# A change to a kernel

A Trainium2 kernel in raw Bass. Each change is traced through the code before it is run; then its result is given, and at the end why.

## The inputs

From the reference program:

~~~python
kernel_name = 'mk_xattn_seq_d1_seqx_r2_4a6faf'
~~~

The reference program's inputs, by name, type and shape:

~~~text
x: float32 [2, 2048, 512]
ctx_1024: float32 [2, 77, 512]
L0_xattn_enc_in_w: float32 [1536, 512]
L0_xattn_enc_in_b: float32 [1536]
L0_xattn_enc_out_w: float32 [512, 512]
L0_xattn_enc_out_b: float32 [512]
L0_xattn_enc_ff1_w: float32 [2048, 512]
L0_xattn_enc_ff1_b: float32 [2048]
L0_xattn_enc_ff2_w: float32 [512, 2048]
L0_xattn_enc_ff2_b: float32 [512]
L0_xattn_enc_n1_s: float32 [512]
L0_xattn_enc_n1_b: float32 [512]
L0_xattn_enc_n2_s: float32 [512]
L0_xattn_enc_n2_b: float32 [512]
L0_xattn_enc_rel: float32 [256, 16]
L0_xattn_dec_sa_in_w: float32 [1536, 512]
L0_xattn_dec_sa_in_b: float32 [1536]
L0_xattn_dec_sa_out_w: float32 [512, 512]
L0_xattn_dec_sa_out_b: float32 [512]
L0_xattn_dec_ca_in_w: float32 [1536, 512]
L0_xattn_dec_ca_in_b: float32 [1536]
L0_xattn_dec_ca_out_w: float32 [512, 512]
L0_xattn_dec_ca_out_b: float32 [512]
L0_xattn_dec_ff1_w: float32 [2048, 512]
L0_xattn_dec_ff1_b: float32 [2048]
L0_xattn_dec_ff2_w: float32 [512, 2048]
L0_xattn_dec_ff2_b: float32 [512]
L0_xattn_dec_n1_s: float32 [512]
L0_xattn_dec_n1_b: float32 [512]
L0_xattn_dec_n2_s: float32 [512]
L0_xattn_dec_n2_b: float32 [512]
L0_xattn_dec_n3_s: float32 [512]
L0_xattn_dec_n3_b: float32 [512]
L0_xattn_dec_rel_self: float32 [256, 16]
L0_xattn_dec_rel_cross: float32 [256, 16]
~~~

## The kernel

This version passes the check below. Parts that the changes do not touch are left out, as marked.

~~~python
from contextlib import ExitStack
import concourse.bass as bass
from concourse import mybir
F32 = mybir.dt.float32
F32R = mybir.dt.float32r
ALU = mybir.AluOpType
ACT = mybir.ActivationFunctionType
AX_X = mybir.AxisListType.X
P = 128
B, T, S, D, H, DFF = 2, 2048, 77, 512, 16, 2048
HD = D // H
KC = D // P
FC = DFF // P
TOK = B * T
GW = 512
NG = TOK // GW
GB = T // GW
TT = GW // P
HC = P // HD
NPAIR = H // 2
KB = T // P
SP = S + 1
VW = HD + 1
QK = 3 * HD + 1
SCALE = float(HD) ** -0.5
# ... lines 26 to 28 left out
SE = B * S
class Core:
    def __init__(self, nc):
        self.nc = nc
        self.scopes = []
# ... lines 34 to 36 left out
    def __exit__(self, *e):
        memory, block, sems = self.scopes.pop()
        block.close()
        if sems:
            with self.nc.Block() as clearing:
                @clearing.sync
                def _(sp):
                    for sem in sems:
                        sp.sem_clear(sem)
        memory.close()
    def sb(self, name, shape, dt=F32):
        return self.scopes[-1][0].enter_context(self.nc.sbuf_tensor(name, shape, dt))
    def ps(self, name, shape):
        return self.scopes[-1][0].enter_context(self.nc.psum_tensor(name, shape, F32))
    def sem(self, name):
        self.scopes[-1][2].append(self.scopes[-1][0].enter_context(self.nc.semaphore(name)))
        return self.scopes[-1][2][-1]
    def sems(self, prefix, names):
        return {n: self.sem(f"{prefix}_{n}") for n in names.split()}
    def block(self):
        return self.scopes[-1][1].enter_context(self.nc.Block())
def raw(ap):
    return ap.bitcast(F32)
def product(pe, out, terms):
    n = 3 * len(terms)
    k = 0
    for (sh, sl), (mh, ml) in terms:
        for s, m in ((sh, mh), (sh, ml), (sl, mh)):
            last = pe.matmul(out, s, m, start=(k == 0), stop=(k == n - 1))
            k += 1
    return last
def waits(engine, sem, value):
    if not (isinstance(value, int) and value <= 0):
        engine.wait_ge(sem, value)
def encoder(k, io, dr, ident, weights):
    nc = k.nc
    with k:
# ... lines 74 to 78 left out
        cols = k.sb("enc_cols", [P, io["enc_cols"].shape[1]])
        vrow = k.sb("enc_vrow", [S, 2, D])
        bias = k.sb("enc_bias", [S, HC, KC, S])
# ... lines 82 to 84 left out
        ones = k.sb("enc_ones", [P, P])
# ... lines 86 to 122 left out
        def _(sp):
# ... lines 124 to 131 left out
            W = 5 * GL
# ... lines 133 to 252 left out
        def _(dve):
# ... lines 254 to 266 left out
            for n, (kind, m) in enumerate(UNITS):
# ... lines 268 to 308 left out
                    dve.tensor_reduce(den[:], sc[:], AX_X, ALU.add).then_inc(s["sum"], 1)
# ... lines 310 to 328 left out
                elif kind == "ff2":
                    ready(n)
                    dve.scalar_tensor_tensor(mem[:, m, :], out[:, 0:SE], cols[:, BF2 + m:BF2 + m + 1], x1[:, m, :],
                                             ALU.add, ALU.add).then_inc(s["mem"], 1)
                elif kind == "ck":
                    ready(n)
                    bk = cols[:, BCK + m:BCK + m + 1]
                    dve.tensor_scalar(sq[:, m, :], out[:, 0:SE], bk, SCALE, ALU.add, ALU.mult).then_inc(s["cs"], 1)
# ... lines 337 to 340 left out
                else:
                    ready(n)
                    if m == 0:
                        dve.memset(cv[:, :, :, HD:VW], 1.0).then_inc(s["one"], 1)
                    dve.wait_ge(s["one"], 1)
                    dve.tensor_tensor(cv[:, m, :, 0:HD], out[0:S, :].rearrange("p (h d) -> p h d", h=H),
                                      vrow[:, 1, :].rearrange("p (h d) -> p h d", h=H), ALU.add).then_inc(s["cv"], 1)
class SplitWeights:
    def __init__(self, k, name, jobs, step):
        self.jobs, self.step = jobs, step
        self.stage = k.sb(f"{name}_stage", [P, 2, step])
        self.s = k.sems(name, "in0 in1 hi lo")
    def load(self, sp, n):
        if n >= 2:
            sp.wait_ge(self.s["lo"], n - 1)
        sp.dma_start(self.stage[:, n % 2, :], self.jobs[n][0]).then_inc(self.s[f"in{n % 2}"], 16)
    def split(self, eng, n):
        _, hi, lo = self.jobs[n]
        eng.wait_ge(self.s[f"in{n % 2}"], 16 * (n // 2 + 1))
        eng.tensor_copy(hi, self.stage[:, n % 2, :]).then_inc(self.s["hi"], 1)
        eng.wait_ge(self.s["hi"], n + 1)
        eng.tensor_tensor(lo, self.stage[:, n % 2, :], raw(hi), ALU.subtract).then_inc(self.s["lo"], 1)
    def run(self, pool):
        for n in range(len(self.jobs)):
            self.load(pool, n)
            if n:
                self.split(pool, n - 1)
        self.split(pool, len(self.jobs) - 1)
class Norm:
    def __init__(self, k, name, sb_cols, ident):
        self.ident, self.cols = ident, sb_cols
# ... lines 372 to 377 left out
        self.hi = k.sb(f"{name}_hi", [P, 2, KC, GW], F32R)
        self.lo = k.sb(f"{name}_lo", [P, 2, KC, GW], F32R)
# ... lines 380 to 407 left out
    def transpose(self, pe, g, chunks=range(KC)):
        s = self.s
        if chunks[0] == 0:
            pe.wait_ge(s["normed"], TT * g + TT)
        for c in chunks:
            waits(pe, s["scaled"], KC * g + c)
            for i in range(TT):
                last = pe.transpose(self.tp[c % 2][:, i * P:(i + 1) * P], self.xn[:, i, c * P:(c + 1) * P], self.ident[:])
            last.then_inc(s["turned"], 1)
    def scale(self, act, g, par, used):
        s = self.s
        for c in range(KC):
            act.wait_ge(s["turned"], KC * g + c + 1)
            waits(act, s["low"], KC * g + c)
            act.activation(self.xf[:, c % 2, :], self.tp[c % 2][:], ACT.Identity, bias=self.cols[:, 1, c:c + 1],
                           scale=self.cols[:, 0, c:c + 1]).then_inc(s["scaled"], 1)
# ... lines 424 to 435 left out
    def pair(self, par, c, cols=slice(None)):
# ... lines 437 to 453 left out
    def cols(self, width):
        start = self.t * (self.unroll * width) + self.i * width
        return slice(start, start + width) if isinstance(start, int) else bass.ds(start, width)
def run(engine, count, slot, unroll=2, nbuf=2, tail=1):
    blocks = count // unroll
    for i in range(unroll):
        slot(Step(0, i, unroll, nbuf), tail * unroll)
    with engine.Fori(1, blocks - tail) as t:
        for i in range(unroll):
            slot(Step(t, i, unroll, nbuf), tail * unroll)
    for t in range(blocks - tail, blocks):
        for i in range(unroll):
            slot(Step(t, i, unroll, nbuf), count - 1 - t * unroll - i)
def decoder_qkv(k, io, dr, ident, w):
    nc = k.nc
    NM = 2 * KC + TT
    with k:
# ... lines 471 to 491 left out
            def slot(g, left):
                if left >= 2:
                    load_x(g + 2)
                for m in range(2 * KC):
                    sp.wait_ge(s["ev"], NM * g + m + 4)
                    c = m % KC
                    dst = dr["qk"][m // KC]
                    sp.dma_start(dst[:, c * P:(c + 1) * P, g.cols(GW)].rearrange("l p t -> p l t"),
                                 raw(qst[:, m % 4])).then_inc(s[f"q{m % 4}"], 16)
                sp.wait_ge(s["ev"], NM * g + NM + 3)
                sp.dma_start(dr["v"][:, :, g.cols(TT), :].rearrange("a p k e -> p a k e"),
                             vst[:, g.par].rearrange("p a k h e -> p a k (h e)")).then_inc(s[f"v{g.par}"], 16)
# ... lines 504 to 509 left out
        def _(pe):
# ... lines 511 to 513 left out
            def slot(g, left):
                norm.wait_ready(pe, g)
                for m in range(NM):
# ... lines 517 to 525 left out
                    mm = product(pe, ring[m % 4][:], terms)
# ... lines 527 to 529 left out
        def _(act):
# ... lines 531 to 533 left out
            def slot(g, left):
                if left:
                    norm.root(act, g + 1)
                for m in range(2 * KC):
                    if m == 4 and left:
                        norm.scale(act, g + 1, 1 - g.par, (s["mm"], NM * g))
                    act.wait_ge(s["mm"], NM * g + m + 1)
                    waits(act, s[f"q{m % 4}"], 16 * (2 * g + m // 4))
                    act.activation(qst[:, m % 4, 0, :], ring[m % 4][:], ACT.Identity,
                                   bias=bcol[:, m:m + 1]).then_inc(s["hi"], 1)
            run(act, NG, slot)
        @block.vector
        def _(dve):
# ... lines 547 to 552 left out
            def slot(g, left):
# ... lines 554 to 556 left out
                for m in range(NM):
# ... lines 558 to 560 left out
                    if m < 2 * KC:
                        dve.wait_ge(s["hi"], 2 * KC * g + m + 1)
                        dve.scalar_tensor_tensor(qst[:, m % 4, 1, :], out[:], bcol[:, m:m + 1],
                                                 raw(qst[:, m % 4, 0, :]), ALU.add, ALU.subtract).then_inc(s["ev"], 1)
                    else:
                        i = m - 2 * KC
                        dve.wait_ge(s["mm"], NM * g + m + 1)
                        if i == 0:
                            waits(dve, s[f"v{g.par}"], 16 * g.uses)
                        dve.tensor_tensor(vst[:, g.par, :, i, :, 0:HD], out[:].rearrange("p (a h d) -> p a h d", a=NPAIR, h=2),
                                          bvrow[:].rearrange("p (a h d) -> p a h d", a=NPAIR, h=2), ALU.add)\
                           .then_inc(s["ev"], 1)
# ... lines 573 to 590 stand in the diff
            if i >= 0:
                out.append((g, kb, i * P, min(2 * P, GW - i * P), 0))
            else:
                out.append((g, kb, 0, P if i == -1 else 0, P))
    return out
def self_max_steps():
    out = []
    for g in range(GB):
        steps = []
        for qb in range(TT * g, TT * (g + 1)):
            end, chunk = (qb + 1) * P, 0
            while end > 0:
                k0 = max(0, end - GW)
                steps.append((qb, k0, end - k0, chunk))
                end, chunk = k0, chunk + 1
# ... lines 606 to 625 left out
def self_attention(k, name, dr, ident, weights):
    nc = k.nc
    N = NPAIR * B
    units, msteps = self_units(), self_max_steps()
    NU, NM = len(units), len(msteps)
    opens = [min(u for u in range(NU) if units[u][0] == g) for g in range(GB)]
    ends = {max(u for u in range(NU) if units[u][0] == g): g for g in range(GB)}
    near = [u for u in range(NU) if units[u][3]]
    NB = len(near)
    turns = [a for a in range(NM) if msteps[a] is TURN]
    late = next(a for a in range(NM) if a not in turns and msteps[a][0] >= KB // 2)
# ... lines 637 to 647 stand in the diff
        j = 2 * u + h
# ... lines 649 to 654 stand in the diff
                yield n, v
            elif left:
                yield n + 1, v - NU
    def steps_at(n, u, left):
        steps = opening[u] if isinstance(n.n, int) and n.n == 0 else usual[u]
        return [(n + d if d else n, a) for d, a in steps if left >= d]
    with k:
        qs = [k.sb(f"{name}_q{i}", [QK, 2, T], F32R) for i in range(2)]
        ks = [k.sb(f"{name}_k{i}", [QK, 2, T], F32R) for i in range(2)]
# ... lines 664 to 678 stand in the diff
        @block.sync
        def _(sp):
            def load(n):
                pair, b = place(n)
                waits(sp, s["av"], NU * n - NU + 1)
                to = n.par
                heads = pair.cols(2)
                sp.dma_start(ub[to][:, :, 2 * P:GW], dr["sa_U"].ap()[heads].rearrange("h p j -> p h j")).then_inc(s[f"in{to}"], 16)
                for done, half in zip((s[f"in{to}"], s[f"rest{to}"]), halves):
                    tok = slice(b * T + half.start, b * T + half.stop)
                    for j in range(3):
                        for h in range(2):
                            for dst, src, parts in ((qs, dr["qk"][0], q_parts), (ks, dr["qk"][1], k_parts)):
                                row = src[parts[h][j], pair.cols(2 * HD), tok].rearrange("(h d) t -> h d t", d=HD)[h]
                                sp.dma_start(raw(dst[to][j * HD:(j + 1) * HD, h, half]), row).then_inc(done, 16)
                sp.dma_start(vs[to][:].rearrange("p k h e -> p k (h e)"),
                             dr["v"][pair.cols(1), :, b * KB:(b + 1) * KB, :].rearrange("a p k e -> (a p) k e"))\
                  .then_inc(s[f"rest{to}"], 16)
                sp.dma_start(tb[to][:], dr["sa_T"].ap()[heads].rearrange("h p j -> p h j")).then_inc(s[f"rest{to}"], 16)
# ... lines 698 to 740 stand in the diff
                    landed(pe, n, "in", 13)
# ... lines 742 to 757 stand in the diff
                if u in opens:
                    pe.wait_ge(s[f"row{g}"], 32 * n + 32)
                w = GW - c0
                for h in range(2):
                    waits(pe, s["exp"], 2 * NU * n + emptied(u, h) + 2)
# ... lines 763 to 781 stand in the diff
                    for i in range(2):
                        if ahead:
                            scores(*ahead[i])
# ... lines 785 to 817 stand in the diff
                dve.memset(raw(t[3 * HD:QK]), 1.0).then_inc(s["init"], 1)
# ... lines 819 to 833 stand in the diff
                    waits(dve, s["max"], GB * n)
                for h in range(2):
# ... lines 836 to 842 stand in the diff
                    else:
                        dve.tensor_reduce(to, tile, AX_X, ALU.max).then_inc(s["red"], 1)
                if a in last_of:
                    g = last_of.index(a)
                    dve.wait_ge(s["red"], 2 * NM * n + 2 * a + 3)
                    dve.tensor_reduce(rmax[:, g].rearrange("p (h b) -> p h b", h=2),
                                      part[:, :, g * TT:(g + 1) * TT, :], AX_X, ALU.max)\
                       .then_inc(s["max"], 1)
            def bias(n, u):
                w, t0 = units[u][3:]
                if w:
                    for h in range(2):
                        dve.wait_ge(s["scores"], 2 * NU * n + 2 * u + h + 1)
# ... lines 856 to 864 stand in the diff
                    for i in range(2):
                        if ahead:
# ... lines 867 to 873 stand in the diff
    NQ, NE = NG * KC, NG * TT
    W = HC * S
    QB, PB, YB = 3, 3, 4
    LEAD, LAG = 2, 5
    with k:
        qb = [k.sb(f"ca_q{i}", [P, 2, GW], F32R) for i in range(QB)]
        kd = [k.sb(f"ca_k{i}", [P, 2, KC, W], F32R) for i in range(B)]
# ... lines 881 to 884 left out
        inv = k.sb("ca_inv", [P, PB * TT, HC])
# ... lines 886 to 893 left out
        ov = k.ps("ca_o", [P, GW])
# ... lines 895 to 900 left out
        def chunk(q):
# ... lines 902 to 910 left out
        def _(sp):
            def load_q(q):
                g, m, _ = chunk(q)
# ... lines 914 to 973 left out
                    pool.tensor_tensor(y[:, e % YB], y[:, e % YB], brow[:], ALU.add).then_inc(s["added"], 1)
# ... lines 975 to 1002 left out
            def values(q):
                g, m, b = chunk(q)
                if q == 0:
                    pe.wait_ge(s["val"], 16 * B)
                pe.wait_ge(s["copied"], HC * (q + 1))
                waits(pe, s["low"], q)
                for j in range(HC):
                    last = pe.matmul(ov[j * HD:(j + 1) * HD, :], cv[:, b, m * HC + j, 0:HD], pt[:, q % 2, j, :],
                                     start=True, stop=True)
                last.then_inc(s["value"], 1)
# ... lines 1013 to 1040 left out
        def _(act):
            def exponent(n):
                act.wait_ge(s["shift"], n + 1)
                r, q = n % (PB * TT), n // TT
                waits(act, s["turned"], HC * (q - PB + 1))
                for j in range(HC):
                    last = act.activation(pq[:, r, j, :], sps[n % 3][:, j * S:(j + 1) * S], ACT.Exp,
                                          bias=ng[:, r, j:j + 1])
                last.then_inc(s["exp"], 1)
# ... lines 1050 to 1054 left out
            def high(q):
                g, m, _ = chunk(q)
# ... lines 1057 to 1070 left out
        def _(dve):
# ... lines 1072 to 1080 left out
                    dve.tensor_tensor(tile, tile, ub[:, n % TT, m * HC:(m + 1) * HC, :], ALU.add).then_inc(s["biased"], 1)
                    dve.wait_ge(s["biased"], nears(n))
                dve.tensor_reduce(ng[:, r], tile, AX_X, ALU.max, negate=True).then_inc(s["shift"], 1)
            def sums(n):
                r = n % (PB * TT)
                dve.wait_ge(s["exp"], n + 1)
                dve.tensor_reduce(den[:, r], pq[:, r], AX_X, ALU.add).then_inc(s["sum"], 1)
# ... lines 1088 to 1091 left out
            def low(q):
                g, m, _ = chunk(q)
# ... lines 1094 to 1099 left out
            for q in slots():
                if has(q - 2):
                    low(q - 2)
                for half in range(2):
# ... lines 1104 to 1107 left out
                    if has(n - 2, TT * NQ):
                        sums(n - 2)
                        sums(n - 1)
                        inverse(n - 2)
                    if half == 0 and has(q - LAG - 1, NE):
                        residual(q - LAG - 1)
            residual(NE - 1)
def attention_out(k, name, io, dr, ident, w, src, dst, wq):
    nc = k.nc
# ... lines 1117 to 1131 stand in the diff
            qst = k.sb(f"{name}o_qst", [P, KC, 2, GW], F32R)
            qps = [k.ps(f"{name}_qps{i}", [P, GW]) for i in range(2)]
            norm = Norm(k, f"{name}_ln", lncols, ident)
            sq = k.sems(f"{name}q", "mm hi ev held q0 q1 q2 q3")
        block = k.block()
        ncol = 48 if wq else 16
# ... lines 1138 to 1155 stand in the diff
                    waits(sp, norm.s["normed"], TT * g - TT)
                sp.dma_start(y[:, g.par], src[:, g.cols(TT), :]).then_inc(s[f"y{g.par}"], 16)
            load_o(Step(0, 0))
            sp.dma_start(brow[:], io[f"{name}_bo"].partition_broadcast(P)).then_inc(s["cols"], 16)
            if wq:
                sp.dma_start(lncols[:], io["ln2"]).then_inc(s["cols"], 16)
                sp.dma_start(bcol[:], io["ca_bq"]).then_inc(s["cols"], 16)
            sp.wait_ge(s["inv"], 1)
            sp.dma_start(dr["inv"].ap().rearrange("h (e t) -> (h e) t", t=E), inv[:]).then_inc(s["invst"], 16)
            sp.wait_ge(s["invst"], 16)
# ... lines 1166 to 1176 left out
            def slot(g, left):
# ... lines 1178 to 1184 left out
                if wq:
                    for m in range(KC):
                        sp.wait_ge(sq["ev"], KC * g + m + 2)
                        sp.sem_inc(sq["held"], 1)
                        sp.dma_start(dr["qk"][0][:, m * P:(m + 1) * P, g.cols(GW)].rearrange("l p t -> p l t"),
                                     raw(qst[:, m])).then_inc(sq[f"q{m}"], 16)
            run(sp, NG, slot, tail=2)
            for i in range(2):
                sp.wait_ge(s[f"st{i}"], 16 * NG // 2)
            for m in range(KC if wq else 0):
# ... lines 1195 to 1206 stand in the diff
                norm.start(pe)
                pe.sem_inc(sq["ev"], 1)
            def project(g):
                waits(pe, s["y"], TT * g)
                for i in range(TT):
                    t = slice(i * P, (i + 1) * P)
                    if i == 0:
                        pe.wait_ge(s["lo"], KC * g + KC)
                    product(pe, ops[i][:], [((oh[:, g.par, c, t], ol[:, g.par, c, t]), (wo_h[:, c, :], wo_l[:, c, :]))
                                            for c in range(KC)]).then_inc(s["mm"], 1)
# ... lines 1217 to 1219 left out
            def slot(g, left):
                if left:
                    project(g + 1)
                if wq:
                    norm.wait_ready(pe, g)
                    for m in range(KC):
                        waits(pe, sq["ev"], KC * g + m)
                        cols = slice(m * P, (m + 1) * P)
                        product(pe, qps[m % 2][:], [((wq[0][:, c, cols], wq[1][:, c, cols]), norm.pair(g.par, c))
                                                    for c in range(KC)]).then_inc(sq["mm"], 1)
                    if left:
                        norm.transpose(pe, g + 1)
            run(pe, NG, slot)
        @block.scalar
        def _(act):
# ... lines 1235 to 1246 left out
            def slot(g, left):
                if left >= 2:
                    high(g + 2)
                if wq and left:
                    norm.root(act, g + 1)
                if wq:
                    for m in range(KC):
                        act.wait_ge(sq["mm"], KC * g + m + 1)
                        waits(act, sq[f"q{m}"], 16 * g)
                        act.activation(qst[:, m, 0, :], qps[m % 2][:], ACT.Identity,
                                       bias=bcol[:, m:m + 1]).then_inc(sq["hi"], 1)
                if wq and left:
                    norm.scale(act, g + 1, 1 - g.par, (sq["mm"], KC * g))
# ... lines 1260 to 1270 stand in the diff
                dve.wait_ge(s["hi"], KC * g + c + 1)
                dve.tensor_tensor(ol[:, g.par, c, :], ot[:, g.par, c, :], raw(oh[:, g.par, c, :]), ALU.subtract)\
                   .then_inc(s["lo"], 1)
            def residual(g, further):
                for i in range(TT):
                    if further:
                        multiply(g + 1, i)
                    dve.wait_ge(s["mm"], TT * g + i + 1)
                    dve.wait_ge(s["biased"], TT * g + i + 1)
                    dve.tensor_tensor(y[:, g.par, i, :], ops[i][:], y[:, g.par, i, :], ALU.add).then_inc(s["y"], 1)
# ... lines 1281 to 1297 left out
            def slot(g, left):
                if left:
                    residual(g + 1, left >= 2)
                if wq:
                    for m in range(KC):
                        dve.wait_ge(sq["hi"], KC * g + m + 1)
                        dve.scalar_tensor_tensor(qst[:, m, 1, :], qps[m % 2][:], bcol[:, m:m + 1],
                                                 raw(qst[:, m, 0, :]), ALU.add, ALU.subtract).then_inc(sq["ev"], 1)
                if wq and left:
                    norm.low(dve, g + 1, 1 - g.par)
            run(dve, NG, slot)
def feed_forward(k, io, dr, ident, w1, w2, W2, src):
    nc = k.nc
    with k:
# ... lines 1312 to 1324 left out
        def _(sp):
# ... lines 1326 to 1332 left out
            def slot(g, left):
                if left:
                    load_y(g + 1)
                sp.wait_ge(s["y"], TT * g + TT)
                sp.dma_start(io["out"][:, g.cols(TT), :], y[:, g.par]).then_inc(s[f"st{g.par}"], 16)
# ... lines 1338 to 1344 left out
            def slot(g, left):
                pool.wait_ge(norm.s["normed"], TT * g + TT)
                for i in range(TT):
                    pool.tensor_tensor(y[:, g.par, i, :], y[:, g.par, i, :], b2[:], ALU.add).then_inc(s["biased"], 1)
            run(pool, NG, slot)
        @block.tensor
        def _(pe):
# ... lines 1352 to 1361 left out
            def second(g, f):
# ... lines 1363 to 1365 left out
                for i in range(TT):
                    t = slice(i * P, (i + 1) * P)
                    for n, (a, b) in enumerate(((hh, w2[0]), (hh, w2[1]), (hl, w2[0]))):
                        last = pe.matmul(ops[i][:], a[:, f % 2, t], b[:, f, :],
# ... lines 1370 to 1373 left out
            def slot(g, left):
                for f in range(FC):
                    if f + 1 < FC:
                        first(g, f + 1)
                    elif left:
                        first(g + 1, 0)
                    if f == 9 and left:
                        norm.transpose(pe, g + 1)
                    if isinstance(g.n, int) and g.n == 0:
                        pe.wait_ge(W2.s["lo"], 2 * f + 2)
                    second(g, f)
            run(pe, NG, slot)
        @block.scalar
        def _(act):
# ... lines 1388 to 1390 left out
            def slot(g, left):
                for f in range(FC):
                    if f == 5 and left:
                        norm.root(act, g + 1)
                    if f == 10 and left:
                        norm.scale(act, g + 1, 1 - g.par, (s["mm"], FC * g))
                    act.wait_ge(s["mm"], FC * g + f + 1)
                    waits(act, s["lo"], FC * g + f)
                    act.activation(hf[:, f % 2, :], fps[f % 2][:], ACT.Relu, bias=b1[:, f:f + 1]).then_inc(s["relu"], 1)
                    act.wait_ge(s["relu"], FC * g + f + 2)
                    waits(act, s["used"], FC * g + f)
                    act.activation(hh[:, f % 2, :], hf[:, f % 2, :], ACT.Copy).then_inc(s["hi"], 1)
            run(act, NG, slot)
        @block.vector
        def _(dve):
# ... lines 1406 to 1409 left out
            def slot(g, left):
                for f in range(FC):
                    if f == 5 and left:
                        dve.wait_ge(s[f"y{1 - g.par}"], 16 * (g + 1).uses + 16)
# ... lines 1414 to 1416 left out
                    dve.wait_ge(s["hi"], FC * g + f + 1)
                    dve.tensor_tensor(hl[:, f % 2, :], hf[:, f % 2, :], raw(hh[:, f % 2, :]), ALU.subtract)\
                       .then_inc(s["lo"], 1)
                dve.wait_ge(s["used"], FC * g + FC + 1)
                for i in range(TT):
                    dve.wait_ge(s["biased"], TT * g + i + 1)
                    dve.tensor_tensor(y[:, g.par, i, :], ops[i][:], y[:, g.par, i, :], ALU.add).then_inc(s["y"], 1)
            run(dve, NG, slot)
def transformer(nc, io):
    k = Core(nc)
# ... lines 1427 to 1440 stand in the diff
        with k:
            wqkv = [k.sb(f"qkv_w{i}", [P, KC, 3 * D], F32R) for i in range(2)]
            with k:
                part = 3 * D // 4
                split = SplitWeights(k, "qkv_w", [(io["sa_wqkv"][:, c, f:f + part], wqkv[0][:, c, f:f + part],
                                                   wqkv[1][:, c, f:f + part]) for c in range(KC) for f in range(0, 3 * D, part)], part)
# ... lines 1447 to 1528 left out
~~~

## The check

Each version is built for the chip and then run in the instruction-level simulator with its race detector on. The run must end, and the outputs must be finite and agree with the reference within bounds. A version can fail by a data race, a semaphore race, a deadlock, NaN or inf, wrong values, a read of memory that it has not written, or a refusal by the build. The simulator fills memory that was never written with NaN and refuses most reads of bytes that still belong to an earlier tile.

## Change 1, to the kernel above

~~~diff
--- before.py
+++ after.py
@@ -573,18 +573,21 @@
             run(dve, NG, slot)
 TURN = (None, None)
 TURN_AFTER = 2
-SELF_ORDER = ((0, 2, 3, 1),
-              (2, 4, 1, 6, 0, 3, 7, 5),
-              (6, 10, 3, 7, 4, 11, 1, 8, 0, 9, 2, 5),
-              (5, 12, 15, 0, 1, 3, 2, 13, 8, 14, 10, 11, 7, 9, 6, 4))
+SELF_PAIRS = (((0, 1), (3, 2)),
+              ((1, 0), (6, 3), (2, 4), (7, 5)),
+              ((5, 0), (1, 10), (4, 9), (11, 3), (2, 7), (6, 8)),
+              ((4, 1), (15, 8), (5, 6), (14, 13), (2, 10), (0, 12), (7, 9), (3, 11)))
+SUMMED_BY_MATMUL = ((2, 5), (3, 4), (3, 7))
+SUMS_AFTER = 2
 STEPS_FROM = 12
-STEPS_PER_UNIT = (2, 2, 1, 0, 2, 0, 1, 0, 2, 1, 1, 1, 2, 0, 2, 1, 1, 0, 2, 1,
-                  1, 2, 1, 1, 2, 1, 2, 0, 1, 1, 1, 2, 1, 0, 1, 1, 1, 2, 0, 1)
+STEPS_PER_UNIT = (3, 2, 0, 2, 1, 0, 1, 1, 1, 1, 1, 0, 1, 1, 2, 2, 1, 1, 1, 1,
+                  1, 1, 1, 1, 2, 1, 2, 1, 1, 1, 1, 1, 1, 1, 1, 1, 1, 1, 0, 1)
 OPENING_STEPS = 16
 OPENING_PER_UNIT = (3,) * 8 + (2, 2, 0, 0)
 def self_units():
     out = []
-    for g, order in enumerate(SELF_ORDER):
+    for g, pairs in enumerate(SELF_PAIRS):
+        order = [kb for pair in pairs for kb in pair]
         assert sorted(order) == list(range(TT * (g + 1))) and order[0] <= TT * g
         for kb in order:
             i = kb - TT * g
@@ -637,11 +640,21 @@
     last_of = [t - TURN_AFTER - 1 for t in turns[:-1]] + [NM - 2]
     NCH = 1 + max(m[3] for m in msteps if m is not TURN)
     usual, opening = self_steps_at(NU, NM)
-    inits = 2 + 1 + 2 + 1 + 1
+    inits = 2 + 1 + 2 + 1 + 2
     halves = [slice(0, T // 2), slice(T // 2, T)]
     q_parts, k_parts = ((0, 0, 1), (1, 0, 0)), ((0, 1, 0), (0, 0, 1))
-    NST = 3
+    NST, NMP, NPR = 3, 3, 8
+    UNROLL = 2
     ROW = (3 * HD, 3 * HD)
+    batch_of = [(g, i) for g, pairs in enumerate(SELF_PAIRS) for i in range(len(pairs)) for _ in range(2)]
+    direct = [u for u in range(NU) if batch_of[u] in SUMMED_BY_MATMUL]
+    pooled = [u for u in range(NU) if u not in direct]
+    NA = len(pooled)
+    pooled_of = [[u for u in pooled if units[u][0] == g] for g in range(GB)]
+    direct_of = [[u for u in direct if units[u][0] == g] for g in range(GB)]
+    assert all(units[us[0]][2] == 0 for us in pooled_of)
+    assert all(units[u][2] == 0 for us in direct_of for u in us[:2])
+    sums_at = {u + 2 * SUMS_AFTER: g for u, g in ends.items()}
     def bank(u, h):
         return (2 * u + h) % NST
     def emptied(u, h):
@@ -649,6 +662,21 @@
         if j >= NST:
             return j - NST
         return max(i for i in range(2 * NU) if i % NST == j) - 2 * NU
+    def reduced(a, h):
+        j = 2 * a + h
+        if j >= NMP:
+            return j - NMP
+        return max(i for i in range(2 * NM) if i % NMP == j) - 2 * NM
+    def added(n, u):
+        return NA * n + pooled.index(u) + 1
+    def sums_due(n, u):
+        if u + 1 in sums_at:
+            yield n, sums_at[u + 1]
+        if u + 1 + NU in sums_at and not (isinstance(n.n, int) and n.n == 0):
+            yield n + -1, sums_at[u + 1 + NU]
+    def sums_left():
+        last = Step(N // UNROLL - 1, UNROLL - 1, UNROLL)
+        return [(last, sums_at[u]) for u in sorted(sums_at) if u >= NU]
     def after(n, u, left):
         for v in (u + 2, u + 3):
             if v < NU:
@@ -664,15 +692,20 @@
         vs = [k.sb(f"{name}_v{i}", [P, KB, 2, VW]) for i in range(2)]
         tb = [k.sb(f"{name}_tb{i}", [P, 2, 2 * P]) for i in range(2)]
         ub = [k.sb(f"{name}_ub{i}", [P, 2, GW]) for i in range(2)]
-        pr = k.sb(f"{name}_pr", [P, 4, 2, GW])
+        pr = k.sb(f"{name}_pr", [P, NPR, 2, GW])
+        acc = [k.sb(f"{name}_acc{i}", [P, 2, GW]) for i in range(2)]
+        ssb = k.sb(f"{name}_ssb", [P, 2, GW])
+        ones = k.sb(f"{name}_ones", [P, HD])
+        zeros = k.sb(f"{name}_zeros", [P, GW])
         part = k.sb(f"{name}_part", [P, 2, KB, NCH])
         rmax = k.sb(f"{name}_rmax", [P, GB, 2 * TT])
         neg = k.sb(f"{name}_neg", [2 * TT, GB, P], F32R)
         osb = k.sb(f"{name}_osb", [P, 2, GW])
         st = [k.ps(f"{name}_st{i}", [P, GW]) for i in range(NST)]
-        mp = [k.ps(f"{name}_mp{i}", [P, 2, GW]) for i in range(2)]
+        mp = [k.ps(f"{name}_mp{i}", [P, GW]) for i in range(NMP)]
+        sm = k.ps(f"{name}_sm", [P, GW])
         ov = k.ps(f"{name}_ov", [P, GW])
-        s = k.sems(name, "init in0 in1 rest0 rest1 scores bias exp av out st0 st1 chunk held red max row0 row1 row2 row3")
+        s = k.sems(name, "init in0 in1 rest0 rest1 scores bias exp av out st0 st1 chunk held red max row0 row1 row2 row3 added summed sumout ss0 ss1")
         block = k.block()
         def place(n):
             return Step(n.t, n.i // B, n.unroll // B), n.i % B
@@ -698,43 +731,78 @@
             def store(n, g):
                 pair, b = place(n)
                 sp.wait_ge(s["out"], GB * n + g + 2)
-                for h in range(2):
-                    sp.dma_start(dr["o"][pair.cols(2)][h, :, b * T + g * GW:b * T + (g + 1) * GW],
-                                 osb[64 * h:64 * h + VW, g % 2, :]).then_inc(s[f"st{g % 2}"], 16)
+                sp.dma_start(dr["o"][:, pair.cols(2 * HD), b * T + g * GW:b * T + (g + 1) * GW],
+                             osb[:, g % 2, :].rearrange("(x r) t -> x r t", x=2)).then_inc(s[f"st{g % 2}"], 16)
+            def store_sums(n, g):
+                pair, b = place(n)
+                sp.wait_ge(s["sumout"], GB * n + g + 2)
+                for x in range(2):
+                    rows = ssb[2 * HD * x:2 * HD * (x + 1), g % 2, :].rearrange("(h r) t -> h r t", h=2)[:, 0, :]
+                    sp.dma_start(dr["sum"][x, pair.cols(2), b * T + g * GW:b * T + (g + 1) * GW], rows)\
+                      .then_inc(s[f"ss{g % 2}"], 16)
             def row(n, g):
                 sp.wait_ge(s["red"], 2 * NM * n + 2 * turns[g] + 3)
                 for h in range(2):
                     sp.dma_start(raw(qs[n.par][ROW[h]:ROW[h] + 1, h, g * GW:(g + 1) * GW]),
                                  raw(neg[h * TT:(h + 1) * TT, g])).then_inc(s[f"row{g}"], 16)
-            load(Step(0, 0))
+            load(Step(0, 0, UNROLL))
             sp.wait_ge(s["init"], inits)
             for g in range(3):
-                row(Step(0, 0), g)
+                row(Step(0, 0, UNROLL), g)
             def slot(n, left):
                 if left >= 1:
                     load(n + 1)
+                if not (isinstance(n.n, int) and n.n == 0):
+                    store_sums(n + -1, 3)
                 store(n, 0)
+                store_sums(n, 0)
                 row(n, 3)
                 store(n, 1)
+                store_sums(n, 1)
                 if left >= 1:
                     row(n + 1, 0)
                     row(n + 1, 1)
                 store(n, 2)
+                store_sums(n, 2)
                 if left >= 1:
                     row(n + 1, 2)
                 store(n, 3)
-            run(sp, N, slot)
+            run(sp, N, slot, UNROLL)
+            for n, g in sums_left():
+                store_sums(n, g)
             for i in range(2):
-                sp.wait_ge(s[f"st{i}"], 16 * N * GB)
+                sp.wait_ge(s[f"st{i}"], 16 * N * GB // 2)
+                sp.wait_ge(s[f"ss{i}"], 16 * N * GB)
         def landed(eng, n, name_, count):
             eng.wait_ge(s[f"{name_}{n.par}"], 16 * count * n.uses + 16 * count)
         @block.gpsimd
         def _(pool):
             pool.wait_ge(s["in0"], 16 * 13)
             weights.run(pool)
+            def add(n, u):
+                g, _, c0, _, _ = units[u]
+                i = pooled_of[g].index(u)
+                if i == 0:
+                    return
+                tile = acc[g % 2]
+                new = pr[:, u % NPR, :, 0:GW - c0]
+                pool.wait_ge(s["exp"], 2 * NU * n + 2 * u + 3)
+                if i == 1:
+                    first = pr[:, pooled_of[g][0] % NPR]
+                    waits(pool, s["summed"], GB * n + g - 1)
+                    pool.tensor_tensor(tile[:, :, c0:GW], first[:, :, c0:GW], new, ALU.add).then_inc(s["added"], 1 if c0 else 2)
+                    if c0:
+                        pool.tensor_copy(tile[:, :, 0:c0], first[:, :, 0:c0]).then_inc(s["added"], 1)
+                else:
+                    pool.wait_ge(s["added"], added(n, u) - 1)
+                    pool.tensor_tensor(tile[:, :, c0:GW], tile[:, :, c0:GW], new, ALU.add).then_inc(s["added"], 1)
+            def slot(n, left):
+                for u in pooled:
+                    add(n, u)
+            run(pool, N, slot, UNROLL)
         @block.tensor
         def _(pe):
-            for name_ in ("exp", "av", "out", "red"):
+            for name_ in ("exp", "av", "out", "red", "sumout"):
                 pe.sem_inc(s[name_], 1)
             def max_step(n, a):
                 if a == 0:
@@ -742,16 +810,16 @@
                 if a == late:
                     landed(pe, n, "rest", 14)
                 if a in turns:
-                    waits(pe, s["red"], 2 * NM * n + 2 * a - 1)
+                    waits(pe, s["red"], 2 * NM * n + reduced(a, 0) + 2)
                     g = turns.index(a)
                     pe.wait_ge(s["max"], GB * n + g + 1)
-                    pe.transpose(mp[a % 2][0:2 * TT, 0, 0:P], rmax[:, g], ident[:]).then_inc(s["chunk"], 2)
+                    pe.transpose(mp[2 * a % NMP][0:2 * TT, 0:P], rmax[:, g], ident[:]).then_inc(s["chunk"], 2)
                     return
                 qb, k0, w, _ = msteps[a]
                 for h in range(2):
                     rows = slice(0, 3 * HD)
-                    waits(pe, s["red"], 2 * NM * n + 2 * a + h - 2)
-                    pe.matmul(mp[a % 2][:, h, 0:w], qs[n.par][rows, h, qb * P:(qb + 1) * P],
+                    waits(pe, s["red"], 2 * NM * n + reduced(a, h) + 2)
+                    pe.matmul(mp[(2 * a + h) % NMP][:, 0:w], qs[n.par][rows, h, qb * P:(qb + 1) * P],
                               ks[n.par][rows, h, k0:k0 + w], start=True, stop=True).then_inc(s["chunk"], 1)
             def scores(n, u):
                 g, kb, c0, _, _ = units[u]
@@ -763,19 +831,43 @@
                     pe.matmul(st[bank(u, h)][:, 0:w], ks[n.par][:, h, kb * P:(kb + 1) * P],
                               qs[n.par][:, h, g * GW + c0:(g + 1) * GW], start=True, stop=True).then_inc(s["scores"], 1)
             def values(n, u):
-                g, kb, c0, _, _ = units[u]
-                if u in opens:
+                g = units[u][0]
+                first, final = u in opens, u + 1 in ends
+                if first:
                     waits(pe, s["out"], GB * n + g + 1)
-                pe.wait_ge(s["exp"], 2 * NU * n + 2 * u + 3)
+                pe.wait_ge(s["exp"], 2 * NU * n + 2 * u + 5)
+                for i in range(2):
+                    _, kb, c0, _, _ = units[u + i]
+                    for h in range(2):
+                        tile = ov[HD * (2 * i + h):HD * (2 * i + h + 1)]
+                        v = vs[n.par][:, kb, h, 0:HD]
+                        if first and c0:
+                            pe.matmul(tile[:, 0:c0], v, zeros[:, 0:c0], start=True, stop=True)
+                        last = pe.matmul(tile[:, c0:GW], v, pr[:, (u + i) % NPR, h, 0:GW - c0], start=first, stop=final)
+                if u in direct:
+                    if u == direct_of[g][0]:
+                        pe.wait_ge(s["sumout"], GB * n + g + 1)
+                    for i in range(2):
+                        c0 = units[u + i][2]
+                        for h in range(2):
+                            last = pe.matmul(sm[HD * (2 * i + h):HD * (2 * i + h + 1), c0:GW], ones[:],
+                                             pr[:, (u + i) % NPR, h, 0:GW - c0], start=(u == direct_of[g][0]),
+                                             stop=(i == 1 and u == direct_of[g][-2]))
+                last.then_inc(s["av"], 2)
+            def add_up(n, g):
+                pe.wait_ge(s["added"], added(n, pooled_of[g][-1]))
+                if not direct_of[g]:
+                    pe.wait_ge(s["sumout"], GB * n + g + 1)
+                    for h in range(2):
+                        pe.matmul(sm[HD * (2 + h):HD * (3 + h)], ones[:], zeros[:], start=True, stop=True)
                 for h in range(2):
-                    last = pe.matmul(ov[64 * h:64 * h + VW, c0:GW], vs[n.par][:, kb, h, :],
-                                     pr[:, u % 4, h, 0:GW - c0], start=(u in opens), stop=(u in ends))
-                last.then_inc(s["av"], 1)
+                    last = pe.matmul(sm[HD * h:HD * (h + 1)], ones[:], acc[g % 2][:, h, :], start=not direct_of[g], stop=True)
+                last.then_inc(s["summed"], 1)
             pe.wait_ge(s["init"], inits)
             for a in range(OPENING_STEPS):
-                max_step(Step(0, 0), a)
-            scores(Step(0, 0), 0)
-            scores(Step(0, 0), 1)
+                max_step(Step(0, 0, UNROLL), a)
+            scores(Step(0, 0, UNROLL), 0)
+            scores(Step(0, 0, UNROLL), 1)
             def slot(n, left):
                 for u in range(0, NU, 2):
                     ahead = list(after(n, u, left))
@@ -785,33 +877,47 @@
                         for m, a in steps_at(n, u + i, left):
                             max_step(m, a)
                     values(n, u)
-                    values(n, u + 1)
-            run(pe, N, slot)
+                    for m, g in sums_due(n, u):
+                        add_up(m, g)
+            run(pe, N, slot, UNROLL)
+            for n, g in sums_left():
+                add_up(n, g)
         @block.scalar
         def _(act):
             def exponent(n, u):
                 w = GW - units[u][2]
-                waits(act, s["av"], NU * n + u - 2)
+                waits(act, s["av"], NU * n + u - NPR + 2)
+                v = (u - NPR) % NU
+                if v in pooled:
+                    waits(act, s["added"], added(n, v) - (NA if u < NPR else 0))
                 for h in range(2):
                     if u in near:
                         act.wait_ge(s["bias"], 2 * NB * n + 2 * near.index(u) + h + 1)
                     else:
                         act.wait_ge(s["scores"], 2 * NU * n + 2 * u + h + 1)
-                    act.activation(pr[:, u % 4, h, 0:w], st[bank(u, h)][:, 0:w], ACT.Exp, scale=SCALE).then_inc(s["exp"], 1)
+                    act.activation(pr[:, u % NPR, h, 0:w], st[bank(u, h)][:, 0:w], ACT.Exp, scale=SCALE).then_inc(s["exp"], 1)
             def empty(n, u):
                 g = ends[u]
                 act.wait_ge(s["av"], NU * n + u + 2)
-                waits(act, s[f"st{g % 2}"], (32 * GB // 2) * n + 32 * (g // 2))
+                waits(act, s[f"st{g % 2}"], (16 * GB // 2) * n + 16 * (g // 2))
                 act.activation(osb[:, g % 2, :], ov[:], ACT.Copy).then_inc(s["out"], 1)
-            exponent(Step(0, 0), 0)
-            exponent(Step(0, 0), 1)
+            def empty_sums(n, g):
+                act.wait_ge(s["summed"], GB * n + g + 1)
+                waits(act, s[f"ss{g % 2}"], (32 * GB // 2) * n + 32 * (g // 2))
+                act.activation(ssb[:, g % 2, :], sm[:], ACT.Copy).then_inc(s["sumout"], 1)
+            exponent(Step(0, 0, UNROLL), 0)
+            exponent(Step(0, 0, UNROLL), 1)
             def slot(n, left):
                 for u in range(0, NU, 2):
                     for m, v in after(n, u, left):
                         exponent(m, v)
                     if u + 1 in ends:
                         empty(n, u + 1)
-            run(act, N, slot)
+                    for m, g in sums_due(n, u):
+                        empty_sums(m, g)
+            run(act, N, slot, UNROLL)
+            for n, g in sums_left():
+                empty_sums(n, g)
         @block.vector
         def _(dve):
             for t in ks:
@@ -819,15 +925,16 @@
             dve.memset(part[:], NEG).then_inc(s["init"], 1)
             for t in ub:
                 dve.memset(t[:, :, 0:2 * P], 0.0).then_inc(s["init"], 1)
-            dve.memset(ov[:], 0.0).then_inc(s["init"], 1)
             dve.memset(mp[0][:], 0.0).then_inc(s["init"], 1)
+            dve.memset(ones[:], 1.0).then_inc(s["init"], 1)
+            dve.memset(zeros[:], 0.0).then_inc(s["init"], 1)
             dve.wait_ge(s["init"], inits)
             def reduce(n, a):
                 if a in turns:
                     dve.wait_ge(s["chunk"], 2 * NM * n + 2 * a + 2)
                     g = turns.index(a)
                     waits(dve, s[f"row{g}"], 32 * n)
-                    dve.tensor_scalar(neg[:, g], mp[a % 2][0:2 * TT, 0, 0:P], -1.0, None, ALU.mult).then_inc(s["red"], 2)
+                    dve.tensor_scalar(neg[:, g], mp[2 * a % NMP][0:2 * TT, 0:P], -1.0, None, ALU.mult).then_inc(s["red"], 2)
                     return
                 qb, _, w, chunk = msteps[a]
                 if a == 0:
@@ -836,7 +943,7 @@
                     dve.wait_ge(s["chunk"], 2 * NM * n + 2 * a + h + 1)
                     if chunk == 0:
                         dve.sem_inc(s["held"], 1)
-                    tile, to = mp[a % 2][:, h, 0:w], part[:, h, qb, chunk:chunk + 1]
+                    tile, to = mp[(2 * a + h) % NMP][:, 0:w], part[:, h, qb, chunk:chunk + 1]
                     if chunk == 0:
                         dve.tensor_tensor_reduce(tile, tile, ub[n.par][:, h, GW - w:GW], 1.0, NEG, ALU.add, ALU.max, to)\
                            .then_inc(s["red"], 1)
@@ -856,9 +963,9 @@
                         tile = st[bank(u, h)][:, 0:w]
                         dve.tensor_tensor(tile, tile, tb[n.par][:, h, t0:t0 + w], ALU.add).then_inc(s["bias"], 1)
             for a in range(OPENING_STEPS):
-                reduce(Step(0, 0), a)
-            bias(Step(0, 0), 0)
-            bias(Step(0, 0), 1)
+                reduce(Step(0, 0, UNROLL), a)
+            bias(Step(0, 0, UNROLL), 0)
+            bias(Step(0, 0, UNROLL), 1)
             def slot(n, left):
                 for u in range(0, NU, 2):
                     ahead = list(after(n, u, left))
@@ -867,7 +974,7 @@
                             bias(*ahead[i])
                         for m, a in steps_at(n, u + i, left):
                             reduce(m, a)
-            run(dve, N, slot)
+            run(dve, N, slot, UNROLL)
 def cross_attention(k, io, dr, ident, w, split, src, dst):
     nc = k.nc
     wo_h, wo_l = w
@@ -1117,15 +1224,16 @@
     wo_h, wo_l = w
     with k:
         ot = k.sb(f"{name}o_ot", [P, 2, KC, GW])
+        o2 = k.sb(f"{name}o_o2", [P, 2, KC, GW])
         rb = k.sb(f"{name}o_rb", [P, 2, KC, GW])
         oh = k.sb(f"{name}o_oh", [P, 2, KC, GW], F32R)
         ol = k.sb(f"{name}o_ol", [P, 2, KC, GW], F32R)
         y = k.sb(f"{name}o_y", [P, 2, TT, D])
-        sums = k.sb(f"{name}o_sums", [P, B * T * H // P])
+        sums = k.sb(f"{name}o_sums", [P, 2, B * T * H // P])
         inv = k.sb(f"{name}o_inv", [P, B * T * H // P])
         brow = k.sb(f"{name}o_brow", [P, D])
         ops = [k.ps(f"{name}_ops{i}", [P, GW]) for i in range(4)]
-        s = k.sems(f"{name}_out", "cols sums inv invst o0 o1 y0 y1 mul hi lo mm biased y st0 st1")
+        s = k.sems(f"{name}_out", "cols sums total inv invst o0 o1 r0 r1 joined y0 y1 mul hi lo mm biased y st0 st1")
         if wq:
             lncols = k.sb(f"{name}o_lncols", [P, 2, KC])
             bcol = k.sb(f"{name}o_bcol", [P, KC])
@@ -1138,18 +1246,18 @@
         @block.sync
         def _(sp):
             E = T * B // P * H
-            sp.dma_start(sums[:],
-                         dr["o"][:, HD, :].rearrange("h (e t) -> h e t", t=E)).then_inc(s["sums"], 16)
+            for x in range(2):
+                sp.dma_start(sums[:, x], dr["sum"][x].rearrange("h (e t) -> h e t", t=E)).then_inc(s["sums"], 16)
             def load_o(g):
                 waits(sp, s["lo"], KC * g - KC)
-                for j in range(HC):
-                    sp.dma_start(ot[j * HD:(j + 1) * HD, g.par],
-                                 dr["o"].rearrange("(c j) d t -> j d c t", j=HC)[j, 0:HD, :, g.cols(GW)]).then_inc(s[f"o{g.par}"], 16)
+                for x, t in enumerate((ot, o2)):
+                    sp.dma_start(t[:, g.par], dr["o"][x].rearrange("(c p) t -> p c t", p=P)[:, :, g.cols(GW)])\
+                      .then_inc(s[f"o{g.par}"], 16)
             def load_inv(g):
                 for j in range(HC):
                     sp.dma_start(rb[j * HD:(j + 1) * HD, g.par],
                                  dr["inv"].ap().rearrange("(c j) t -> j c t", j=HC)[j, :, g.cols(GW)].partition_broadcast(HD))\
-                      .then_inc(s[f"o{g.par}"], 16)
+                      .then_inc(s[f"r{g.par}"], 16)
             def load_y(g):
                 waits(sp, s[f"st{g.par}"], 16 * g.uses)
                 if wq:
@@ -1195,12 +1303,21 @@
                 sp.wait_ge(sq[f"q{m}"], 16 * NG)
         @block.gpsimd
         def _(pool):
+            def join(g):
+                pool.wait_ge(s[f"o{g.par}"], 32 * g.uses + 32)
+                for c in range(KC):
+                    pool.tensor_tensor(ot[:, g.par, c, :], ot[:, g.par, c, :], o2[:, g.par, c, :], ALU.add)\
+                        .then_inc(s["joined"], 1)
+            join(Step(0, 0))
+            join(Step(0, 1))
             pool.wait_ge(s["cols"], ncol)
             def slot(g, left):
+                if left >= 2:
+                    join(g + 2)
                 pool.wait_ge(s[f"y{g.par}"], 16 * g.uses + 16)
                 for i in range(TT):
                     pool.tensor_tensor(y[:, g.par, i, :], y[:, g.par, i, :], brow[:], ALU.add).then_inc(s["biased"], 1)
-            run(pool, NG, slot)
+            run(pool, NG, slot, tail=2)
         @block.tensor
         def _(pe):
             if wq:
@@ -1260,11 +1377,14 @@
             run(act, NG, slot)
         @block.vector
         def _(dve):
-            dve.wait_ge(s["sums"], 16)
-            dve.reciprocal(inv[:], sums[:]).then_inc(s["inv"], 1)
+            dve.wait_ge(s["sums"], 32)
+            dve.tensor_tensor(sums[:, 0], sums[:, 0], sums[:, 1], ALU.add).then_inc(s["total"], 1)
+            dve.wait_ge(s["total"], 1)
+            dve.reciprocal(inv[:], sums[:, 0]).then_inc(s["inv"], 1)
             def multiply(g, c):
                 if c == 0:
-                    dve.wait_ge(s[f"o{g.par}"], 128 * g.uses + 128)
+                    dve.wait_ge(s[f"r{g.par}"], 64 * g.uses + 64)
+                dve.wait_ge(s["joined"], KC * g + c + 1)
                 dve.tensor_tensor(ot[:, g.par, c, :], ot[:, g.par, c, :], rb[:, g.par, c, :], ALU.mult)\
                    .then_inc(s["mul"], 1)
             def low(g, c):
@@ -1427,14 +1547,14 @@
     scratch = lambda name, shape: nc.dram_tensor(f"scratch_{name}", shape, F32, kind="Internal")
     q, kk = scratch("q", (2, D, TOK)), scratch("k", (2, D, TOK))
     y1, y2 = scratch("y1", (P, NG * TT, D)), scratch("y2", (P, NG * TT, D))
-    o = scratch("o", (H, VW, TOK))
+    o, sums = scratch("o", (2, D, TOK)), scratch("sum", (2, H, TOK))
     dr = {
         "rows": scratch("rows", (H, 5, GL)), "en_B": scratch("en_B", (H, S, S)),
         "sa_T": scratch("sa_T", (H, P, 2 * P)), "sa_U": scratch("sa_U", (H, P, 2 * P)),
         "ca_U": scratch("ca_U", (H, 2 * P, S)),
         "ck": scratch("ck", (B, 2, D, S)), "cv": scratch("cv", (NPAIR, B, S, 2 * VW)),
         "qk": (q.ap(), kk.ap()), "v": scratch("v", (NPAIR, P, B * KB, 2 * VW)).ap(),
-        "o": o.ap(), "inv": scratch("inv", (H, TOK)),
+        "o": o.ap(), "sum": sums.ap(), "inv": scratch("inv", (H, TOK)),
     }
     with k:
         ident = k.sb("ident", [P, P])
~~~

### Trace

1. The diff in order.
 - Constants: `SELF_PAIRS` replaces `SELF_ORDER`; `SUMMED_BY_MATMUL`, `SUMS_AFTER` are new and the step schedules change.
 - Setup: `inits` becomes 8, `NMP` = 3, `NPR` = 8; `pooled`, `direct`, `sums_at`, `reduced`, `added` and `sums_due` are new.
 - Memory: `pr` has 8 slots; `acc`, `ssb`, `ones`, `zeros` and PSUM `sm` are new; `mp` becomes three single banks; semaphores `added`, `summed`, `sumout`, `ss0`, `ss1` appear.
 - SP: `store` takes one DMA and `store_sums` is added.
 - Pool: `add` sums probability tiles after the weights.
 - PE: `values` works on a pair in four column tiles; `add_up` writes `sm`.
 - ACT: `exponent` waits on `av` and `added`; `empty_sums` is new.
 - DVE: the memset of `ov` goes, those of `ones` and `zeros` come; `reduce` uses the `mp` ring.
 - Output stage: two halves of `o` are joined on Pool, two halves of the sums on DVE; DRAM shapes change.

2. PSUM and init counts. `st` takes 3 banks, `mp` 3, `sm` 1, `ov` 1: eight in all. The `init` increments are ks 2, part 1, ub 2, mp 1, ones 1, zeros 1 = 8, equal to `inits`.

3. Is anything read from `ov` that was never written, now that its memset is gone? For g=0, u=0 the pair is kb 0 (c0=0) and kb 1 (c0=128). Tiles at partitions 0 and 32 get all 512 columns. Tiles at 64 and 96 get columns 0:128 from `zeros`, then 128:512 with start=True. The second start clears written-bits of the bank in that quadrant, not data. The next pair, kb 3 and kb 2, begins at 384 and 256, so it adds only where bits are set. Columns 0:128 stay zero and are never added to. Starts 0, 32, 64, 96 are legal column tiles. This place holds.

4. `sm`. Groups 0 and 1 have no direct pair: `add_up` writes partitions 64:128 from zeros and 0:64 from `acc`. Group 2 has direct batch 5, kb 6 and 8, both c0=0; group 3 has batches 4 and 7, all c0=0. All four quadrants start there and `acc` adds onto 0:64. The first writer of each group waits for `sumout` at GB*n+g+1, which with PE's initial 1 means the previous group is copied out. Group 2's sums fall at sums_at 27 and group 3's first direct pair at u=32, so program order agrees.

5. The `mp` ring. After index j is reduced, `red` is 1+j+1. `reduced(a,h)+2` asks exactly that for j-3. A turn adds 2 to both counters, so the index 2a+1 is covered. For j<3 the negative index names the last index of the same bank in the previous trip.

6. `av` against `pr` reuse. A pair at even u brings `av` to 1+NU*n+u+2. `exponent(8)` waits for 8-8+2 = 2, first met at 3, when the pair 0, 1 is done. `exponent(9)` waits for 3, the same event. In the middle, u=21 waits for 15; pair 12, 13 brings 15. PE's reads of the slot are ordered.

7. Pool's reads of the slot are the other half. In group 0, `pooled_of[0]` is [0, 1, 2, 3]. Trip n=0:
 - u=0 gives i=0, which returns with no increment.
 - u=1 gives i=1, c0=128. It waits for `exp` at 5, then issues `pool.tensor_tensor(tile[:, :, c0:GW], first[:, :, c0:GW], new, ALU.add).then_inc(s["added"], 1 if c0 else 2)`, taking `added` to 1.
 - Then `pool.tensor_copy(tile[:, :, 0:c0], first[:, :, 0:c0]).then_inc(s["added"], 1)` takes it to 2. This copy reads `pr[:, 0, :, 0:128]`.
 - u=2 waits for `added` at 2, u=3 for 3.

8. What does the overwriter of slot 0 wait for? `exponent(0, 8)` has v = 0, which is in `pooled`, and u is not below NPR, so it waits for `added(n, 0)` = 0+0+1 = 1. That is met by the tensor_tensor alone. The copy is the next Pool instruction and may still be reading. `exponent(8)` then writes `pr[:, 0, h, 0:w]`. Unit 8 is in group 1 with kb 2, so c0=0, w=512 and columns 0:128 are covered. The writes overlap the copy's source.

9. Does another chain order the copy before `exponent(8)`? Its `av` wait leads to PE's `values(0)`, which waits only for `exp`, `out` and the like. Its `scores`/`bias` wait leads to PE and DVE, neither of which waits for `added` before that point: `add_up` for group 0 waits for `added` = 4, but `sums_at` is 3+4 = 7, so it is issued at u=6 after `scores(8)`. On ACT, `after(6)` issues `exponent(8)` and `exponent(9)` ahead of `empty_sums` of group 0. `exponent(9)` asks for 2, yet comes later. Nothing closes the gap.

10. Can it happen in time? On the first trip Pool begins with `weights.run(pool)`, so ACT can be parked at `added` >= 1 and is then released as the copy starts. The Trainium skill's GPSIMD page says completion gates whoever waits on that instruction's semaphore; it gives no cover for the following instruction. In later trips the wait is NA*n+1, met by the same tensor_tensor.

11. Do other groups share it? Group 1 begins kb 1, 0; group 2 kb 5, 0; group 3 kb 4, 1. Their second unit has c0=0, so one instruction adds 2 and the wait for base+1 needs that whole instruction. Only group 0 is exposed, once in every trip.

12. Remaining places. `acc[g%2]` is rewritten after `summed` reaches GB*n+g-1, which means group g-2 was consumed. `store_sums` adds 32 per group to `ss`, and `empty_sums` waits for 32*(GB//2)*n+32*(g//2): consistent. The last wait 16*N*GB equals 32*N*GB/2. In the output stage `o` receives two DMAs of 16 and `join` waits for 32 per use; `multiply` waits for `joined`, and `load_o` for `lo`, which follows join and multiply. DVE's total of the sums is waited for before the reciprocal. Weight and other outer buffers are left out, so the SBUF total cannot be formed.

13. Weighing. Build, step counts and PSUM contents show no fault in printed lines. The unordered pair is Pool's `tensor_copy` reading slot 0, columns 0:128, against ACT's `exponent(8)` writing it. It is present on every trip whatever the schedule, and the race detector should name it before any wrong value is compared. The forecast is a data race.

Verdict before the run: it fails with a data race (chance of passing: 13 in 100).

### Result

The version was refused by the build.

~~~text
AssertionError: Cannot rearrange SBTensorHandle or PSumTensorHandle across different partitions
  line 770, in _: run(sp, N, slot, UNROLL)
  line 460, in run: slot(Step(0, i, unroll, nbuf), tail * unroll)
  line 757, in slot: store(n, 0)
  line 735, in store: osb[:, g % 2, :].rearrange("(x r) t -> x r t", x=2)).then_inc(s[f"st{g % 2}"], 16)
~~~

## Why change 1 failed

Another version passed the same check. Against the failing version (the hunks that bear on the fault; 3 others are left out):

~~~diff
--- before.py
+++ after.py
@@ -731,15 +734,12 @@
             def store(n, g):
                 pair, b = place(n)
                 sp.wait_ge(s["out"], GB * n + g + 2)
-                sp.dma_start(dr["o"][:, pair.cols(2 * HD), b * T + g * GW:b * T + (g + 1) * GW],
-                             osb[:, g % 2, :].rearrange("(x r) t -> x r t", x=2)).then_inc(s[f"st{g % 2}"], 16)
+                sp.dma_start(dr["o"][pair.cols(P), b * T + g * GW:b * T + (g + 1) * GW], osb[:, g % 2, :])                  .then_inc(s[f"st{g % 2}"], 16)
             def store_sums(n, g):
                 pair, b = place(n)
                 sp.wait_ge(s["sumout"], GB * n + g + 2)
-                for x in range(2):
-                    rows = ssb[2 * HD * x:2 * HD * (x + 1), g % 2, :].rearrange("(h r) t -> h r t", h=2)[:, 0, :]
-                    sp.dma_start(dr["sum"][x, pair.cols(2), b * T + g * GW:b * T + (g + 1) * GW], rows)\
-                      .then_inc(s[f"ss{g % 2}"], 16)
+                sp.dma_start(dr["sum"][pair.cols(4), b * T + g * GW:b * T + (g + 1) * GW], ssb[0:P:HD, g % 2, :])\
+                  .then_inc(s[f"ss{g % 2}"], 16)
             def row(n, g):
                 sp.wait_ge(s["red"], 2 * NM * n + 2 * turns[g] + 3)
                 for h in range(2):
@@ -772,7 +772,7 @@
                 store_sums(n, g)
             for i in range(2):
                 sp.wait_ge(s[f"st{i}"], 16 * N * GB // 2)
-                sp.wait_ge(s[f"ss{i}"], 16 * N * GB)
+                sp.wait_ge(s[f"ss{i}"], 16 * N * GB // 2)
         def landed(eng, n, name_, count):
             eng.wait_ge(s[f"{name_}{n.par}"], 16 * count * n.uses + 16 * count)
         @block.gpsimd
@@ -903,7 +903,7 @@
                 act.activation(osb[:, g % 2, :], ov[:], ACT.Copy).then_inc(s["out"], 1)
             def empty_sums(n, g):
                 act.wait_ge(s["summed"], GB * n + g + 1)
-                waits(act, s[f"ss{g % 2}"], (32 * GB // 2) * n + 32 * (g // 2))
+                waits(act, s[f"ss{g % 2}"], (16 * GB // 2) * n + 16 * (g // 2))
                 act.activation(ssb[:, g % 2, :], sm[:], ACT.Copy).then_inc(s["sumout"], 1)
             exponent(Step(0, 0, UNROLL), 0)
             exponent(Step(0, 0, UNROLL), 1)
@@ -1247,12 +1247,14 @@
         def _(sp):
             E = T * B // P * H
             for x in range(2):
-                sp.dma_start(sums[:, x], dr["sum"][x].rearrange("h (e t) -> h e t", t=E)).then_inc(s["sums"], 16)
+                sp.dma_start(sums[:, x], dr["sum"].rearrange("(a x h) (e t) -> x a (h e) t", x=2, h=2, t=E)[x]).then_inc(s["sums"], 16)
             def load_o(g):
                 waits(sp, s["lo"], KC * g - KC)
                 for x, t in enumerate((ot, o2)):
-                    sp.dma_start(t[:, g.par], dr["o"][x].rearrange("(c p) t -> p c t", p=P)[:, :, g.cols(GW)])\
-                      .then_inc(s[f"o{g.par}"], 16)
+                    for j in range(2):
+                        sp.dma_start(t[2 * HD * j:2 * HD * (j + 1), g.par],
+                                     dr["o"].rearrange("(c j x r) t -> x j r c t", j=2, x=2, r=2 * HD)[x, j, :, :, g.cols(GW)])\
+                          .then_inc(s[f"o{g.par}"], 16)
             def load_inv(g):
                 for j in range(HC):
                     sp.dma_start(rb[j * HD:(j + 1) * HD, g.par],
@@ -1304,7 +1306,7 @@
         @block.gpsimd
         def _(pool):
             def join(g):
-                pool.wait_ge(s[f"o{g.par}"], 32 * g.uses + 32)
+                pool.wait_ge(s[f"o{g.par}"], 64 * g.uses + 64)
                 for c in range(KC):
                     pool.tensor_tensor(ot[:, g.par, c, :], ot[:, g.par, c, :], o2[:, g.par, c, :], ALU.add)\
                         .then_inc(s["joined"], 1)
@@ -1547,7 +1549,7 @@
     scratch = lambda name, shape: nc.dram_tensor(f"scratch_{name}", shape, F32, kind="Internal")
     q, kk = scratch("q", (2, D, TOK)), scratch("k", (2, D, TOK))
     y1, y2 = scratch("y1", (P, NG * TT, D)), scratch("y2", (P, NG * TT, D))
-    o, sums = scratch("o", (2, D, TOK)), scratch("sum", (2, H, TOK))
+    o, sums = scratch("o", (2 * D, TOK)), scratch("sum", (2 * H, TOK))
     dr = {
         "rows": scratch("rows", (H, 5, GL)), "en_B": scratch("en_B", (H, S, S)),
         "sa_T": scratch("sa_T", (H, P, 2 * P)), "sa_U": scratch("sa_U", (H, P, 2 * P)),
~~~

The message names `osb[:, g % 2, :].rearrange("(x r) t -> x r t", x=2)` in `store`. `osb` is `[P, 2, GW]`, so the slice has 128 partitions in its first dimension. The pattern splits them into x=2 and r=64, which leaves two dimensions that both walk partitions. The builder refuses this for an SBUF handle; that rule comes from the message. SP's first `slot` with `UNROLL` reaches it at `store(n, 0)`, because `store_sums(n + -1, 3)` is skipped while `n.n` is 0.

`store_sums` has a second split of the partition dimension behind it, which the build never reached and would likely refuse too: `rearrange("(h r) t -> h r t", h=2)[:, 0, :]`, which splits 64 partitions before selecting.

The repair cures the cause. `osb[:, g % 2, :]` and `ssb[0:P:HD, g % 2, :]` keep partitions in dimension 0. Scratch `o` becomes `(2 * D, TOK)` and `sum` becomes `(2 * H, TOK)`, so each pair's 128 rows and 4 sums are consecutive. The x/j/r split moves to the DRAM side, in the reads of `load_o` and of the sums. The counts follow: `ss` takes 16 per group instead of 32, and `join` waits for 64 per use because `load_o` now issues four DMAs.

On a chip. The build refuses this version, so no program exists and nothing reaches a chip.

The trace in hindsight. Step 12 went through the stores and loads by semaphore count only and never looked at the shape of `osb[:, g % 2, :].rearrange("(x r) t -> x r t", x=2)`. Step 13 then said that the build showed no fault, which is false. The printed code would have shown it: `osb` has P as its first dimension, and the removed line used a plain range, `osb[64 * h:64 * h + VW, g % 2, :]`. The Trainium skill's SBUF page says that an operand's partitions come from dim 0 alone. Its DMA page warns of an SBUF-side pattern whose later dimension steps partitions, but says that it builds; here the builder refused it.

The race of steps 7 to 10 is a separate matter, not run in this version. Its reading of the counts stands: `added` reaches 1 before the following `tensor_copy`. The printed hunks of the passing version do not show Pool's `add`, so they do not tell whether that version has it. Step 13 was wrong to rank it first, since a refusal at build precedes any simulation.

To carry over. When a change adds a rearrange to the SBUF side of a DMA, check whether it splits the partition dimension; put the split on the DRAM side or use a partition slice, and check this before counting semaphores.
